# A change to a kernel

A Trainium2 kernel in raw Bass. Each change is traced through the code before it is run; then its result is given, and at the end why.

## The inputs

From the reference program:

~~~python
kernel_name = 'mk_recurrent_d1_jaxref_r8_89405d'
_drawn_inputs = setup_inputs
def setup_inputs(seed: int=0):
    np.random.seed(seed)
    _w = jnp.asarray
    def _L0_attn_setup():
        import jax, jax.numpy as jnp
        import numpy as np
        D = 128
        H = 16
        DH = D // H
        key = jax.random.key(seed)
        ks = jax.random.split(key, 7)
        s = 0.02
        return {'z': jax.random.normal(ks[0], (8, 128, D), dtype=jnp.float32), 'ln_w': jnp.ones((D,), dtype=jnp.float32), 'ln_b': jnp.zeros((D,), dtype=jnp.float32), 'W_qkv': jax.random.normal(ks[1], (D, 3 * D), dtype=jnp.float32) * s, 'b_qkv': jnp.zeros((3 * D,), dtype=jnp.float32), 'W_proj': jax.random.normal(ks[2], (D, D), dtype=jnp.float32) * s, 'b_proj': jnp.zeros((D,), dtype=jnp.float32)}
    _L0_attn_in = _L0_attn_setup()
    def _L0_ffn_setup():
        import jax, jax.numpy as jnp
        import numpy as np
        from jax import lax
        D = 128
        H = 512
        E = 8
        TOPK = 2
        key = jax.random.key(seed)
        ks = jax.random.split(key, 7)
        s = 0.02
        return {'x': jax.random.normal(ks[0], (2, 256, D), dtype=jnp.float32), 'W1': jax.random.normal(ks[1], (E, D, H), dtype=jnp.float32) * s, 'b1': jnp.zeros((E, H), dtype=jnp.float32), 'W2': jax.random.normal(ks[2], (E, H, D), dtype=jnp.float32) * s, 'b2': jnp.zeros((E, D), dtype=jnp.float32), 'Wr': jax.random.normal(ks[3], (D, E), dtype=jnp.float32) * s, 'br': jnp.zeros((E,), dtype=jnp.float32)}
    _L0_ffn_in = _L0_ffn_setup()
    _d = {'L0_attn_z': _L0_attn_in['z'], 'L0_attn_ln_w': _L0_attn_in['ln_w'], 'L0_attn_ln_b': _L0_attn_in['ln_b'], 'L0_attn_W_qkv': _L0_attn_in['W_qkv'], 'L0_attn_b_qkv': _L0_attn_in['b_qkv'], 'L0_attn_W_proj': _L0_attn_in['W_proj'], 'L0_attn_b_proj': _L0_attn_in['b_proj'], 'L0_ffn_W1': _L0_ffn_in['W1'], 'L0_ffn_b1': _L0_ffn_in['b1'], 'L0_ffn_W2': _L0_ffn_in['W2'], 'L0_ffn_b2': _L0_ffn_in['b2'], 'L0_ffn_Wr': _L0_ffn_in['Wr'], 'L0_ffn_br': _L0_ffn_in['br']}
    _x0 = _d['L0_attn_z']
    _d['L0_attn_z'] = jax.random.normal(jax.random.fold_in(jax.random.key(seed), 1), (4, 1024, 128), dtype=_x0.dtype)
    del _x0
    return _d
def setup_inputs(seed=0):
    import zlib
    import numpy as np
    out = dict(_drawn_inputs(seed))
    spreads = {'L0_attn_ln_w': (1.0, 0.6),
     'L0_attn_ln_b': (0.0, 0.8),
     'L0_attn_b_qkv': (0.0, 0.8),
     'L0_attn_b_proj': (0.0, 0.8),
     'L0_ffn_b1': (0.0, 0.8),
     'L0_ffn_b2': (0.0, 0.1),
     'L0_ffn_br': (0.0, 0.1)}
    factors = {'L0_attn_W_qkv': 8.0, 'L0_attn_W_proj': 8.0, 'L0_ffn_W1': 2.961, 'L0_ffn_W2': 2.671}
    for name, (base, spread) in spreads.items():
        noise = np.random.default_rng([zlib.crc32(name.encode()), seed]).standard_normal(out[name].shape)
        drawn = base * np.exp(spread * noise) if base else spread * noise
        out[name] = jnp.asarray(drawn.astype(out[name].dtype))
    for name, factor in factors.items():
        out[name] = (out[name] * factor).astype(out[name].dtype)
    return out
~~~

## The kernel

This version passes the check below. Parts that the changes do not touch are left out, as marked.

~~~python
from contextlib import ExitStack
import concourse.bass as bass
from concourse import mybir
ALU = mybir.AluOpType
ACT = mybir.ActivationFunctionType
AX = mybir.AxisListType
F32 = mybir.dt.float32
F32R = mybir.dt.float32r
BF16 = mybir.dt.bfloat16
I32 = mybir.dt.int32
P = 128
TG = 512
TT = TG // P
# ... lines 14 to 20 left out
class Chain:
    def __init__(self, eng, sem):
        self.eng, self.sem, self.n = eng, sem, 0
    def mark(self, ins):
        self.n += 1
        ins.then_inc(self.sem, 1)
# ... lines 27 to 37 left out
def attention_and_experts(nc, x, ln_w, ln_b, w_qkv, b_qkv, w_proj, b_proj, w1, b1, w2, b2, w_r, b_r, out):
    B, N, D = x.shape
    E, _, HID = w1.shape
    H = 16
    DH = D // H
    SCALE = float(DH) ** -0.5
    NG = B * N // TG
    HC = HID // P
    HT = E * HC
    KT = N // P
# ... lines 48 to 51 left out
    PAIRS = B * H // 2
    PB = H // 2
    QROWS = DH * SLOTS
    SROWS = QROWS + PARTS
    VR = DH + 1
# ... lines 57 to 64 left out
    assert D == P and N % TG == 0 and N // TG == 2 and HID % P == 0 and SROWS <= HALF
    x_g = x.rearrange("b (g t p) d -> (b g) p t d", p=P, t=TT)
    out_g = out.rearrange("b (g t p) d -> (b g) p t d", p=P, t=TT)
    q_dram = nc.dram_tensor("q_rows_dram", (B, D, SLOTS, N), BF16, kind="Internal").ap()
    k_dram = nc.dram_tensor("k_rows_dram", (B, D, SLOTS, N), BF16, kind="Internal").ap()
    w_dram = nc.dram_tensor("expert_w_dram", (NG, TT, E, P), F32, kind="Internal").ap()
    r_dram = nc.dram_tensor("rden_dram", (PAIRS, 2 * 2, TG), F32, kind="Internal").ap()
    m_dram = nc.dram_tensor("neg_max_dram", (PAIRS, 2, VC // NT, N), BF16, kind="Internal").ap()
    with ExitStack() as ctx:
# ... lines 74 to 77 left out
        xh = sb("xn_t_hi", [P, NG, TG], F32R)
        xl = sb("xn_t_lo", [P, NG, TG], F32R)
        ffn = sb("ffn_t", [P, NG, TG])
        v_sb = sb("v_sb", [P, B * KT, H, VR])
# ... lines 82 to 92 left out
        fs = lambda name, shape, dt=F32: sb(name, shape, dt, ffn_ctx)
        w1h = fs("w1_hi", [P, E, HID], F32R)
        w1l = fs("w1_lo", [P, E, HID], F32R)
        w2h = fs("w2_hi", [P, E, SC * D], F32R)
        w2l = fs("w2_lo", [P, E, SC * D], F32R)
        w2f = fs("w2_full", [P, E, D])
        wbc = fs("expert_w_bc", [P, WBR, TG])
        hh = fs("h_hi", [P, HR, TG], F32R)
        hl = fs("h_lo", [P, HR, TG], F32R)
        h32 = fs("h_split", [P, FR, TG])
        hf = fs("h_full", [P, 2, TG])
        prod = fs("prod", [P, 2, TG])
        acc = fs("acc", [P, TG])
        xz = fs("xz", [P, TT, D])
        xnT = fs("xn_t", [P, TG])
        znT = fs("zn_t", [P, TG])
# ... lines 109 to 115 stand in the diff
        mv = fs("mean_var", [P, TT, 2])
        nwt = fs("newton", [P, 7, TT])
        lg = fs("logits", [P, TT, E])
        top = fs("top8", [P, TT, 8])
        rt = fs("router", [P, 6, TT, E])
        rs = fs("router_sum", [P, 2, TT])
        wT = xnT[0:TT * E, 0:P]
# ... lines 123 to 126 left out
        v_raw = v_sb[:, KT:, :, :].rearrange("p t h r -> p (t h r)")
        att_ctx = ExitStack()
        ats = lambda name, shape, dt=F32: sb(name, shape, dt, att_ctx)
        p_sb = ats("p_ring", [P, PR, 2, 2, TG])
        wp_sb = ats("wp_sb", [P, D])
        o_sb = ats("o_sb", [P, 2, TG])
        heads = ats("heads_t", [P, NG, TG])
        rden_t = ats("rden_t", [P, 2, 2, TG])
        den = ats("den", [P, 2, 2 * 2 * TG // P])
        rden = ats("rden", [P, 2, 2 * 2 * TG // P])
        wp_last = ats("wp_last", [2 * DH, D])
        rden_last = ats("rden_last", [P, 2, 2, TT])
        msa = ats("msa", [P, 2, TT, 2 * DH])
        msaT = ats("msa_t", [2 * DH, 2, TG])
        y = ats("y", [P, NG, TG])
        x_out = ats("x_out", [P, NG, TT, D])
        att_ctx.close()
# ... lines 144 to 149 stand in the diff
        def scores_at(s):
            return second_bank if s == 1 else scores_bank[s % 2]
        early_bank = [bank[6], bank[7]]
        MAXES = [(p, t, c) for p in range(PAIRS) for t in range(NT) for c in range(2)]
        EARLY_PAIRS = 9
        EARLY = EARLY_PAIRS * 4 * NT + 2 * NT
        BLOCKS = PAIRS * KT
# ... lines 157 to 189 left out
        C_LNW, C_LNB, C_BQ, C_BK, C_BP = (HT + E + i for i in range(5))
        NROW = HT + E + 5
        BESIDE = NG - NG // B
        def col(i):
            return cols[:, i:i + 1]
        sems = {}
        def S(name):
            if name not in sems:
                sems[name] = sem("s_" + name)
            return sems[name]
        s_wbc = [sem(f"s_wbc{e}") for e in range(E)]
        def wait(eng, name, it, per, k):
            if isinstance(it, int):
                if it * per + k > 0:
                    eng.wait_ge(S(name), it * per + k)
            else:
                eng.wait_ge(S(name), it * per + k)
        def raw_slot(n):
            return n if n < RAW + RAW_V else n - RAW - RAW_V
        def raw(n):
            k = raw_slot(n)
            return w_raw[:, k, :] if k < RAW else v_raw[:, (k - RAW) * TG:(k - RAW + 1) * TG]
        def weights_lo(eng, n):
# ... lines 213 to 215 left out
            w = HID if n % 2 == 0 else SC * D
            eng.tensor_tensor(lo[:, e, :], raw(n)[:, 0:w], hi[:, e, :].bitcast(F32), ALU.subtract)\
                .then_inc(S("w_lo"), 1)
# ... lines 219 to 256 left out
        def expert_phase(experts, pre, first=None, extra=None, foremost=None):
            full = range(HT)
            extra = extra or {}
            for g in range(NG):
                now = {k: steps for k, steps in experts(g).items() if g or k not in AHEAD.values()}
# ... lines 262 to 270 left out
        def sp_weight(sp, n):
            e, slot = n // 2, raw_slot(n)
            if slot < n:
                sp.wait_ge(S("w_lo"), slot + 1)
# ... lines 275 to 277 left out
            else:
                sp.dma_start(dst[:, 0:SC * D].rearrange("p (c d) -> p c d", c=SC),
                             w2[e, 0:SC * P, :].rearrange("(c p) d -> p c d", p=P)).then_inc(S(f"w_raw{slot}"), 16)
        def sp_load_x(sp, g):
            wait(sp, "t2", g, 1, 0)
# ... lines 283 to 288 left out
        def sp_store_qk(sp, g):
            b, half = g // 2, g % 2
            tokens = slice(half * TG, (half + 1) * TG) if isinstance(g, int) else bass.ds(half * TG, TG)
# ... lines 292 to 311 left out
        def sp_rows(sp, p, q_to, k_to, name):
            b, slot = p // PB, p % 2
            for hh in range(2):
                h = 2 * (p % PB) + hh
                rows = slice(HALF * hh, HALF * hh + QROWS)
                for t, to in ((q_dram, q_to[rows, slot, :]),
                              (k_dram, k_to[rows, slot, hh, :] if k_to is k_m else k_to[rows, slot, :])):
                    rows_of = t[b].rearrange("(h d) s t -> h (d s) t", d=DH)[h]
# ... lines 320 to 331 left out
        def sp_heads(sp, p):
            b, slot = p // PB, p % 2
            sp.wait_ge(S("oe"), p + 1)
            for hh in range(2):
                h = 2 * (p % PB) + hh
                for a in range(2):
                    at = VC * (2 * hh + a)
                    sp.dma_start(heads[DH * h:DH * (h + 1), 2 * b + a, :], o_sb[at:at + DH, slot, :])\
                        .then_inc(S(f"o_st{slot}"), 16)
            n = TG // den.shape[2]
            sp.dma_start(den[:, slot, :], o_sb[DH:P:VC, slot, :].rearrange("a (n k) -> a n k", n=n))\
# ... lines 343 to 348 left out
        def sp_rden_in(sp, p):
# ... lines 350 to 353 left out
            for hh in range(2):
                h = 2 * (p % PB) + hh
                sp.dma_start(rden_t[DH * h:DH * (h + 1), b % 2, :, :].rearrange("r a t -> r (a t)"),
                             r_dram[p, 2 * hh:2 * hh + 2, :].rearrange("a t -> (a t)").partition_broadcast(DH))\
# ... lines 358 to 366 left out
        @block.sync
        def _(sp):
            sp_load_x(sp, 0)
            for r0, r1, src in ((0, HT, b1.rearrange("e (c p) -> (e c) p", p=P)), (HT, HT + E, b2),
                                (C_LNW, C_LNW + 1, ln_w.rearrange("(a p) -> a p", a=1)),
                                (C_LNB, C_LNB + 1, ln_b.rearrange("(a p) -> a p", a=1)),
                                (C_BQ, C_BQ + 2, b_qkv[0:2 * D].rearrange("(a p) -> a p", p=P)),
# ... lines 374 to 380 stand in the diff
            for n in (2, 3):
                sp_weight(sp, n)
            sp.dma_start(bv_bc[:, :], b_qkv[2 * D:3 * D].partition_broadcast(P)).then_inc(S("bv"), 16)
            sp.dma_start(w2f[:, :, :], w2.rearrange("e (c p) d -> p e c d", p=P)[:, :, SC, :]).then_inc(S("w2f"), 16)
            for n in range(4, RAW + RAW_V):
                sp_weight(sp, n)
            sp_load_x(sp, 1)
# ... lines 388 to 422 left out
            sp.dma_start(wp_last[:, :], w_proj[D - 2 * DH:D, :]).then_inc(S("wp"), 16)
# ... lines 424 to 454 left out
        def _(pool):
            pool.memset(nwt[:, 3, :], -0.5).then_inc(S("pool"), 1)
# ... lines 457 to 461 left out
            ch = Chain(pool, S("pool_own"))
            def pre(g):
                def rest(w):
                    def step():
                        wait(pool, ("qf", "kf")[w], g, 1, 1)
                        pool.tensor_tensor(qkf[:, w, :], qkf[:, w, :], qkp[:, w, 0, :], ALU.subtract)\
                            .then_inc(S("r1"), 1)
                    return step
                def third(w):
                    def step():
                        wait(pool, "p1", g, 2, w + 1)
# ... lines 473 to 480 stand in the diff
                if p > 1:
                    pool.wait_ge(S("mT"), p - 1)
                r = nm[:, slot, :, :]
                part = [nmp[:, slot, :, i, :] for i in range(PARTS)]
                ch.mark(pool.tensor_copy(part[0], r))
                ch.sync()
                ch.mark(pool.tensor_tensor(r, r, part[0], ALU.subtract))
                ch.sync()
                ch.mark(pool.tensor_copy(part[1], r))
                ch.end()
                pool.tensor_tensor(part[2], r, part[1], ALU.subtract).then_inc(S("nmp"), 1)
            def rsqrt(g, k):
                def step():
                    v, r, shift = nwt[:, 0, :], nwt[:, 1, :], nwt[:, 2, :]
                    if k == 1:
                        wait(pool, "mom", g, 1, 1)
                        ch.mark(pool.tensor_scalar(v, mv[:, :, 1], EPS, None, ALU.add))
                        ch.sync()
                        ch.mark(pool.tensor_tensor(r, v, nwt[:, 3, :], ALU.pow))
                        ch.sync()
                        ch.mark(pool.tensor_tensor(shift, mv[:, :, 0], r, ALU.mult))
                        ch.end()
                        pool.tensor_scalar(nwt[:, 5, :], shift, -1.0, None, ALU.mult).then_inc(S("nwt"), 1)
                    else:
                        ch.mark(pool.tensor_tensor(v, mv[:, :, 1], r, ALU.mult))
                        ch.sync()
                        ch.mark(pool.tensor_tensor(v, v, r, ALU.mult))
                        ch.sync()
                        ch.mark(pool.tensor_scalar(v, v, EPS, None, ALU.add))
                        ch.end()
                        pool.tensor_tensor(nwt[:, 4, :], v, nwt[:, 3, :], ALU.pow).then_inc(S("nwt"), 1)
                return step
            def experts(g):
                def add(e):
                    def step():
                        wait(pool, "stt", g, E, e + 1)
                        if e > 1:
                            wait(pool, "acc", g, E - 1, e - 1)
                        pool.tensor_tensor(acc[:, :], acc[:, :], prod[:, e % 2, :], ALU.add).then_inc(S("acc"), 1)
                    return step
                def low_h(i):
                    def step():
                        j = nth(i)
                        wait(pool, "h32", g, HS, j + 1)
                        before = chunk(j - HR) if j >= HR else chunk(j - HR + HS) - HT
                        wait(pool, "m2", g, HT, before + 1)
                        pool.tensor_tensor(hl[:, (g * HS + j) % HR, :], h32[:, (g * HS + j) % FR, :],
                                           hh[:, (g * HS + j) % HR, :].bitcast(F32), ALU.subtract)\
                            .then_inc(S("hl_p"), 1)
                    return step
                plan = {4 * e + 8: [add(e)] for e in range(1, E - 1)}
# ... lines 532 to 540 left out
            def value_ones():
                pool.wait_ge(S("w_lo"), 2 * E)
                pool.memset(v_sb[:, :, :, DH:VR], 1.0).then_inc(S("v_ones"), 1)
            def normalise_heads(b):
                last = b == B - 1
                rows = slice(0, D - 2 * DH) if last else slice(0, D)
# ... lines 547 to 549 left out
                for a in range(2):
                    g = 2 * b + a
                    pool.tensor_tensor(heads[rows, g, :], heads[rows, g, :], rden_t[rows, b % 2, a, :], ALU.mult)\
# ... lines 553 to 562 left out
            for p in range(EARLY_PAIRS, PAIRS):
                g = p - EARLY_PAIRS
                if g < NG:
                    pool.tensor_tensor(y[:, g, :], xh[:, g, :].bitcast(F32), xl[:, g, :].bitcast(F32),
                                       ALU.add).then_inc(S("xf"), 1)
# ... lines 568 to 572 left out
        def _(act):
            act.wait_ge(S("cols_t"), 1)
            act.activation(cols[:, 0:NROW], b7[:, 0:NROW], ACT.Copy).then_inc(S("cols"), 1)
            def weights_hi(n, half=None):
                e, slot = n // 2, raw_slot(n)
                hi = (w1h, w2h)[n % 2]
                w = (HID if n % 2 == 0 else SC * D)
# ... lines 580 to 582 left out
                i = act.activation(hi[:, e, at], raw(n)[:, at], ACT.Copy)
                if half != 0:
                    i.then_inc(S("w_hi"), 1)
            def pre(g):
                def normalise():
                    wait(act, "nwt", g, 2, 1)
                    for t in range(TT if g else ACT_TILES):
                        i = act.activation(xz[:, t, :], xz[:, t, :], ACT.Identity, scale=nwt[:, 1, t:t + 1],
                                           bias=nwt[:, 5, t:t + 1])
                    i.then_inc(S("xn"), 1)
                def x_t():
                    wait(act, "t1", g, 1, 1)
                    wait(act, "xl", g, 1, 0)
                    wait(act, "lg", g, 1, 0)
                    wait(act, "w_st", g, 16, 0)
                    act.activation(xnT[:, :], b5[:, :], ACT.Copy).then_inc(S("xnT"), 1)
                    act.activation(xh[:, g, :], b5[:, :], ACT.Copy).then_inc(S("xh"), 1)
                def z_t():
# ... lines 601 to 607 stand in the diff
                    wait(act, "nwt", g, 2, 2)
                    wait(act, "t1", g, 1, 1)
                    for t in range(TT):
                        i = act.activation(xz[:, t, :], xz[:, t, :], ACT.Copy, scale=nwt[:, 4, t:t + 1])
                    i.then_inc(S("zn"), 1)
                def qk(w):
                    def step():
                        wait(act, ("q", "k")[w], g, 1, 1)
                        wait(act, "qp", g, 2, w - 1)
                        if w == 0 and g > 1:
                            act.wait_ge(S("gated"), g - 1)
                        bk, bias = ((b5, C_BQ), (b6, C_BK))[w]
                        act.activation(qkf[:, w, :], bk[:, :], ACT.Identity, bias=col(bias))
                        wait(act, "qp_st", g, QP_ST, 0)
                        act.activation(qkp[:, w, 0, :], bk[:, :], ACT.Identity, bias=col(bias))\
                            .then_inc(S(("qf", "kf")[w]), 1)
                    return step
                def tanh():
                    wait(act, "dlt", g, 1, 1)
                    act.activation(rt[:, 1, :, :], rt[:, 0, :, :], ACT.Tanh, scale=0.5).then_inc(S("th"), 1)
                def w_t():
# ... lines 629 to 635 stand in the diff
                        wait(act, "h", g, HT, i + 1)
                        up = bank[i % 2][:, :]
                        if not split(i):
                            wait(act, "m2", g, HT, i + 1 - 2 * HC)
                            act.activation(hf[:, (i // HC) % 2, :], up, ACT.Gelu, bias=col(C_B1 + i))\
                                .then_inc(S("hf"), 1)
                            return
                        j = nth(i)
                        before = chunk(j - HR) if j >= HR else chunk(j - HR + HS) - HT
                        wait(act, "m2", g, HT, before + 1)
                        act.activation(hh[:, (g * HS + j) % HR, :], up, ACT.Gelu, bias=col(C_B1 + i))\
                            .then_inc(S("hh"), 1)
                        hl_done(act, g, chunk(j - FR) if j >= FR else chunk(j - FR + HS) - HT)
                        act.activation(h32[:, (g * HS + j) % FR, :], up, ACT.Gelu, bias=col(C_B1 + i))\
                            .then_inc(S("h32"), 1)
                    return step
                def gate():
                    wait(act, "acc", g, E - 1, E - 1)
                    act.wait_ge(S("qp"), 2 * (g + 2))
                    act.activation(gt, ffn[:, g, :], ACT.Tanh, scale=0.5).then_inc(S("gate"), 1)
# ... lines 656 to 668 left out
            def o_copy(p):
# ... lines 670 to 673 left out
                act.activation(o_sb[:, p % 2, :], o_bank[:, :], ACT.Copy).then_inc(S("oe"), 1)
            for n in range(BLOCKS):
                p, kt = divmod(n, KT)
                for a in range(2):
# ... lines 678 to 681 left out
                    act.activation(p_sb[:, n % PR, a, :, :].rearrange("p h t -> p (h t)"), scores_at(s),
                                   ACT.Exp, scale=SCALE).then_inc(S("P"), 1)
# ... lines 684 to 688 left out
            act.activation(msaT[:, 0, :], bank[0][0:2 * DH, :], ACT.Copy).then_inc(S("tmc_a"), 1)
        @block.tensor
        def _(pe):
            pe.wait_ge(S("ident"), 1)
            pe.wait_ge(S("rows"), 6 * 16)
            pe.transpose(b7[:, 0:NROW], rows[0:NROW, :], ident[0:NROW, 0:NROW]).then_inc(S("cols_t"), 1)
            def pre(g):
                def t1():
                    if g == 0:
                        pe.wait_ge(S("xn_v"), 1)
                    else:
                        wait(pe, "xn", g, 1, 1)
                    wait(pe, "wT", g, 1, 0)
                    for t in (range(TT) if g else [*range(ACT_TILES, TT), *range(ACT_TILES)]):
                        if g == 0 and t == 0:
                            pe.wait_ge(S("xn"), 1)
                        m = pe.transpose(b5[:, t * P:(t + 1) * P], xz[:, t, :], ident[:, :])
# ... lines 706 to 712 stand in the diff
                def logits():
                    wait(pe, "xh", g, 1, 1)
# ... lines 715 to 726 stand in the diff
                    pe.matmul(b6[:, :], wqkv_sb[:, D:2 * D], znT[:, :], start=True, stop=True).then_inc(S("k"), 1)
                def w_t():
                    wait(pe, "w", g, 1, 1)
                    wait(pe, "qf", g, 1, 1)
                    pe.transpose(b5[0:TT * E, 0:P], rt[:, 5, :, :].rearrange("p t e -> p (t e)"), ident[:, :])\
                        .then_inc(S("wt"), 1)
                def v():
                    wait(pe, "kf", g, 1, 1)
                    for t in range(TT):
# ... lines 736 to 742 stand in the diff
                        if i == 0:
                            wait(pe, "xl", g, 1, 1)
                        if isinstance(g, int) and g == 0 and i % HC == 0:
                            pe.wait_ge(S("w_lo"), 2 * (i // HC) + 1)
                        gelu_done(pe, g, i - 2)
                        e, c = i // HC, i % HC
                        o = bank[i % 2][:, :]
                        ws = slice(c * P, (c + 1) * P)
                        pe.matmul(o, w1l[:, e, ws], G(xh, g), start=True, stop=False)
                        pe.matmul(o, w1h[:, e, ws], G(xh, g), start=False, stop=False)
                        pe.matmul(o, w1h[:, e, ws], G(xl, g), start=False, stop=True).then_inc(S("h"), 1)
                    return step
                def down(i):
                    def step():
                        e, c = i // HC, i % HC
                        if c == 0:
                            wait(pe, "stt", g, E, e - 1)
                            if g == 0:
                                pe.wait_ge(S("w_lo"), 2 * e + 2)
                        o = bank[2 + e % 2][:, :]
                        ws = slice(c * D, (c + 1) * D)
                        if not split(i):
                            wait(pe, "hf", g, E, e + 1)
                            if isinstance(g, int) and g == 0 and e == 0:
                                pe.wait_ge(S("w2f"), 16)
                            pe.matmul(o, w2f[:, e, :], hf[:, e % 2, :], start=False, stop=True).then_inc(S("m2"), 1)
                            return
                        j = nth(i)
                        at = (g * HS + j) % HR
                        wait(pe, "hh", g, HS, j + 1)
                        pe.matmul(o, w2l[:, e, ws], hh[:, at, :], start=(c == 0), stop=False)
                        pe.matmul(o, w2h[:, e, ws], hh[:, at, :], start=False, stop=False)
                        hl_done(pe, g, i)
                        pe.matmul(o, w2h[:, e, ws], hl[:, at, :], start=False, stop=False).then_inc(S("m2"), 1)
                    return step
                plan = {i: [up(i)] for i in range(HT)}
                for i in range(HT):
                    plan.setdefault(i + 3, []).append(down(i))
                return plan
            def early_scores(m):
# ... lines 783 to 788 stand in the diff
                          k_m[:, p % 2, hh, c * TG:(c + 1) * TG], start=True, stop=True).then_inc(S("M"), 1)
            def max_scores(u):
                p, t, c, hh = SINGLES[u]
                if (t, c, hh) == (0, 0, 1):
                    pe.wait_ge(S(f"mst{p % 2}"), 64 * (p // 2 + 1))
                leads = u % TRIO == TRIO - 1 or u == issue_order(range(u - u % TRIO, u - u % TRIO + 2))[0]
                if u < TRIO and leads:
                    pe.wait_ge(S("R"), EARLY)
                    pe.wait_ge(S("vd"), NG)
# ... lines 798 to 800 left out
                pe.matmul(max_bank(u)[:, :], q_m[rows, p % 2, t * P:(t + 1) * P],
                          k_m[rows, p % 2, hh, c * TG:(c + 1) * TG], start=True, stop=True).then_inc(S("M"), 1)
            def scores(s, singles):
# ... lines 804 to 811 left out
                for hh in range(2):
                    rows = slice(HALF * hh, HALF * hh + SROWS)
                    i = pe.matmul(scores_at(s)[:, hh * TG:(hh + 1) * TG], k_s[rows, slot, kt * P:(kt + 1) * P],
                                  q_s[rows, slot, a * TG:(a + 1) * TG], start=True, stop=True)
# ... lines 816 to 831 left out
            def pv(n):
# ... lines 833 to 842 left out
                for hh in range(2):
                    for a in range(2):
                        at = VC * (2 * hh + a)
                        i = pe.matmul(o_bank[at:at + VR, :], v_sb[:, b * KT + kt, 2 * (p % PB) + hh, :],
# ... lines 847 to 855 left out
            def last_turn(a):
                pe.wait_ge(S("od"), 1)
                pe.wait_ge(S("P"), 2 * BLOCKS)
                for j in range(TT):
                    m = pe.transpose(bank[a][0:2 * DH, j * P:(j + 1) * P], msa[:, a, j, :], ident[:, :])
                m.then_inc(S("tm"), 1)
            def project(g):
# ... lines 863 to 867 left out
                rows = slice(0, D) if g < BESIDE else slice(0, D - 2 * DH)
# ... lines 869 to 923 left out
        def _(dve):
            ch = Chain(dve, S("dve_own"))
            def spread(t0, t1):
                def step():
                    for t in range(t0, t1):
                        i = dve.bn_stats(st1[:, t, :], xz[:, t, :])
                    ch.mark(i)
                return step
            def pre(g):
                def moments():
                    ch.sync()
                    wait(dve, "nwt", g, 2, 0)
# ... lines 936 to 938 left out
                def normalise_rest():
                    wait(dve, "nwt", g, 2, 1)
                    for t in range(ACT_TILES, TT):
                        i = dve.tensor_scalar(xz[:, t, :], xz[:, t, :], nwt[:, 1, t:t + 1], nwt[:, 5, t:t + 1],
                                              ALU.mult, ALU.add)
                    i.then_inc(S("xn_v"), 1)
                def x_here():
                    wait(dve, "x", g, 16, 16)
                def low_x():
                    wait(dve, "xh", g, 1, 1)
                    dve.tensor_tensor(G(xl, g), xnT[:, :], G(xh, g).bitcast(F32), ALU.subtract)\
                        .then_inc(S("xl"), 1)
                def router_top():
# ... lines 952 to 958 stand in the diff
                        i = dve.max(top[:, t, :], lg[:, t, :])
                    ch.mark(i)
                    ch.sync()
                    dve.tensor_tensor(rt[:, 0, :, :], lg[:, :, :], top[:, :, 0:1].broadcast_to([P, TT, E]),
                                      ALU.subtract).then_inc(S("dlt"), 1)
                    ch.mark(dve.tensor_tensor(rt[:, 2, :, :], lg[:, :, :], top[:, :, 1:2].broadcast_to([P, TT, E]),
                                              ALU.is_ge))
                def router_weights():
                    wait(dve, "th", g, 1, 1)
                    ch.mark(dve.tensor_scalar(rt[:, 3, :, :], rt[:, 1, :, :], 1.0, None, ALU.add))
                    ch.mark(dve.tensor_scalar(rt[:, 4, :, :], rt[:, 1, :, :], -1.0, 1.0, ALU.mult, ALU.add))
                    ch.sync()
                    ch.mark(dve.reciprocal(rt[:, 4, :, :], rt[:, 4, :, :]))
                    ch.sync()
                    ch.mark(dve.tensor_tensor(rt[:, 3, :, :], rt[:, 3, :, :], rt[:, 4, :, :], ALU.mult))
                def router_sum():
                    ch.sync()
                    ch.mark(dve.tensor_tensor(rt[:, 3, :, :], rt[:, 3, :, :], rt[:, 2, :, :], ALU.mult))
                    ch.sync()
                    ch.mark(dve.tensor_reduce(rs[:, 0, :], rt[:, 3, :, :], AX.X, ALU.add))
                    ch.sync()
                    ch.mark(dve.reciprocal(rs[:, 1, :], rs[:, 0, :]))
                def router_done():
                    ch.end()
                    wait(dve, "wt", g, 1, 0)
                    dve.tensor_tensor(rt[:, 5, :, :], rt[:, 3, :, :],
                                      rs[:, 1, :].unsqueeze(2).broadcast_to([P, TT, E]), ALU.mult)\
                        .then_inc(S("w"), 1)
                def second(w):
                    def step():
                        wait(dve, "r1", g, 2, w + 1)
                        dve.tensor_copy(qkp[:, w, 1, :], qkf[:, w, :]).then_inc(S("p1"), 1)
                    return step
                def values():
                    wait(dve, "v", g, 1, 1)
                    if g == 0:
                        dve.wait_ge(S("bv"), 16)
                    if g == 2:
                        dve.wait_ge(S("w_lo"), 2 * E)
                    dst = v_sb[:, g * TT:(g + 1) * TT, :, 0:DH] if isinstance(g, int) else \
                        v_sb[:, bass.ds(g * TT, TT), :, 0:DH]
# ... lines 1000 to 1008 stand in the diff
                        j = nth(i)
                        wait(dve, "h32", g, HS, j + 1)
                        before = chunk(j - HR) if j >= HR else chunk(j - HR + HS) - HT
                        wait(dve, "m2", g, HT, before + 1)
                        dve.tensor_tensor(hl[:, (g * HS + j) % HR, :], h32[:, (g * HS + j) % FR, :],
                                          hh[:, (g * HS + j) % HR, :].bitcast(F32), ALU.subtract)\
                            .then_inc(S("hl_v"), 1)
                    return step
                def combine(e):
                    def step():
                        wait(dve, "m2", g, HT, (e + 1) * HC)
                        if isinstance(g, int):
                            dve.wait_ge(s_wbc[e], 16 * (g + 1))
                        else:
                            dve.wait_ge(s_wbc[e], 16 * g + 16)
                        if e == 0:
                            wait(dve, "acc", g, E - 1, 0)
                        if e > 2:
                            wait(dve, "acc", g, E - 1, e - 2)
                        dst = prod[:, e % 2, :] if e else acc[:, :]
                        dve.scalar_tensor_tensor(dst, bank[2 + e % 2][:, :], col(C_B2 + e), wbc[:, e % WBR, :],
                                                 ALU.add, ALU.mult).then_inc(S("stt"), 1)
                    return step
                def total():
                    wait(dve, "stt", g, E, E)
                    wait(dve, "acc", g, E - 1, E - 2)
                    dve.tensor_tensor(G(ffn, g), acc[:, :], prod[:, (E - 1) % 2, :], ALU.add).then_inc(S("acc"), 1)
                def gated():
                    wait(dve, "gate", g, 1, 1)
                    dve.scalar_tensor_tensor(ffn[:, g, :], gt, 1.0, ffn[:, g, :], ALU.add, ALU.mult)\
# ... lines 1039 to 1047 left out
            def row_max(units):
# ... lines 1049 to 1057 left out
                if len(at) == 2:
                    dve.tensor_reduce(flat[:, at[0]:at[1] + 1:at[1] - at[0]],
                                      psum[:, 5 * TG:7 * TG].rearrange("p (u t) -> p u t", u=2), AX.X, ALU.max,
# ... lines 1061 to 1077 left out
                def step():
                    p, t, c, hh = ALL_SINGLES[m]
                    if p >= MXR and (t, c, hh) == (0, 0, 1):
                        dve.wait_ge(S("mn"), p - MXR + 1)
                    dve.wait_ge(S("M"), m + 1)
                    dve.tensor_reduce(mx[:, p % MXR, c, hh * NT + t:hh * NT + t + 1], early_bank[m % 2], AX.X, ALU.max,
                                      negate=True).then_inc(S("R"), 1)
                return step
# ... lines 1086 to 1092 stand in the diff
            for m in range(EARLY):
                passes.setdefault(EARLY_AT[m], []).append(early_max(m))
            for p in range(EARLY_PAIRS):
                beside.setdefault(EARLY_MIN[p], []).append(lambda p=p: half_min(p))
                beside.setdefault(EARLY_TURN[p], []).append(lambda p=p: max_turn(p))
            prepare_first(pre, experts, {9: lo([0]), 13: lo([1]), 14: lo([2]), 17: lo([3]), 27: lo([4]), 29: lo([5])}, AHEAD_V)
            expert_phase(experts, pre, first={2 * (n - 6) + 3: lo([n]) for n in range(6, 2 * E)}, extra=beside, foremost=passes)
# ... lines 1100 to 1105 left out
            def last_head_out():
                dve.wait_ge(S("ot"), 1)
                turned = o_bank[:, :].rearrange("p (j h a r) -> p h a j r", h=2, a=2, r=VC)
                dve.reciprocal(rden_last[:, :, :, :], turned[:, :, :, :, DH]).then_inc(S("rd"), 1)
                dve.wait_ge(S("rd"), PAIRS)
                for hh in range(2):
                    i = dve.tensor_tensor(msa[:, :, :, DH * hh:DH * (hh + 1)], turned[:, hh, :, :, 0:DH],
                                          rden_last[:, hh, :, :].unsqueeze(3).broadcast_to([P, 2, TT, DH]), ALU.mult)
                i.then_inc(S("od"), 1)
            def last_copy():
                dve.wait_ge(S("tm"), 2)
                dve.tensor_copy(msaT[:, 1, :], bank[1][0:2 * DH, :]).then_inc(S("tmc"), 1)
            def sum_y(g):
                wait(dve, "tp", 0, 0, g + 1)
                wait(dve, "xf", 0, 0, g + 1)
                dve.scalar_tensor_tensor(y[:, g, :], project_bank(g)[:, :], col(C_BP), y[:, g, :],
                                         ALU.add, ALU.add).then_inc(S("y"), 1)
            def gate_y(g):
                wait(dve, "gated", 0, 0, g + 1)
                wait(dve, "y", 0, 0, g + 1)
                dve.tensor_tensor(y[:, g, :], y[:, g, :], ffn[:, g, :], ALU.mult).then_inc(S("yg"), 1)
            def sum_gate(g):
# ... lines 1128 to 1132 left out
                dve.scalar_tensor_tensor(y[:, g, :], project_bank(g)[:, :], col(C_BP), ffn[:, g, :],
                                         ALU.add, ALU.mult).then_inc(S("yg"), 1)
            def finish(g):
# ... lines 1136 to 1139 left out
                dve.scalar_tensor_tensor(dst, y_bank(g)[:, :].rearrange("p (t d) -> p t d", d=D),
                                         0.5 if g < NG - 1 else 1.0, dst,
                                         ALU.mult, ALU.add).then_inc(S("ty"), 1)
# ... lines 1143 to 1146 left out
            dve.wait_ge(S("vd"), NG)
# ... lines 1148 to 1190 left out
~~~

## The check

Each version is built for the chip and then run in the instruction-level simulator with its race detector on. The run must end, and the outputs must be finite and agree with the reference within bounds. A version can fail by a data race, a semaphore race, a deadlock, NaN or inf, wrong values, a read of memory that it has not written, or a refusal by the build. The simulator fills memory that was never written with NaN and refuses most reads of bytes that still belong to an earlier tile.

## Change 1, to the kernel above

~~~diff
--- before.py
+++ after.py
@@ -109,7 +109,8 @@
         qkf = fs("qk_full", [P, 2, TG])
         qkp = fs("qk_parts", [P, 2, PARTS, TG], BF16)
         wqkv_sb = fs("wqkv_sb", [P, 3 * D])
-        wr_sb = fs("wr_sb", [P, E])
+        wvr_sb = fs("wvr_sb", [P, D + E])
+        wr_sb = wvr_sb[:, D:D + E]
         bv_bc = fs("bv_bc", [P, D])
         br_bc = fs("br_bc", [P, E])
         st1 = fs("bn_parts", [P, TT, 6])
@@ -144,6 +145,8 @@
         psum = ctx.enter_context(nc.psum_tensor("psum", [P, 8 * TG], F32))
         bank = [psum[:, i * TG:(i + 1) * TG] for i in range(8)]
         b5, b6, b7 = bank[5], bank[4], bank[7]
+        lv_at = 5 * TG - (D + E)
+        lv = psum[:, lv_at:lv_at + TT * (D + E)].rearrange("p (t c) -> p t c", c=D + E)
         scores_bank = [psum[:, 2 * i * TG:(2 * i + 2) * TG] for i in range(2)]
         o_bank = bank[4]
         second_bank = psum[:, 5 * TG:7 * TG]
@@ -374,7 +377,7 @@
                                 (C_BP, C_BP + 1, b_proj.rearrange("(a p) -> a p", a=1))):
                 sp.dma_start(rows[r0:r1, :], src).then_inc(S("rows"), 16)
             sp_weight(sp, 0)
-            sp.dma_start(wr_sb[:, :], w_r).then_inc(S("wr"), 16)
+            sp.dma_start(wr_sb, w_r).then_inc(S("wr"), 16)
             sp_weight(sp, 1)
             sp.dma_start(wqkv_sb[:, :], w_qkv).then_inc(S("wqkv"), 16)
             sp.dma_start(br_bc[:, :], b_r.partition_broadcast(P)).then_inc(S("br"), 16)
@@ -473,8 +476,11 @@
                         pool.tensor_tensor(qkp[:, w, 2, :], qkf[:, w, :], qkp[:, w, 1, :], ALU.subtract)\
                             .then_inc(S("qp"), 1)
                     return step
-                return {4: [rsqrt(g, 1)], 8: [rsqrt(g, 2)], 21: [rest(0)], 22: [rest(1)],
-                        25: [third(0)], 26: [third(1)]}
+                if g == 0:
+                    return {4: [rsqrt(g, 1)], 8: [rsqrt(g, 2)], 21: [rest(0)], 22: [rest(1)],
+                            25: [third(0)], 26: [third(1)]}
+                return {4: [rsqrt(g, 1)], 8: [rsqrt(g, 2)], 23: [rest(0)], 25: [rest(1)],
+                        27: [third(0)], 28: [third(1)]}
             def neg_parts(p):
                 slot = p % 2
                 pool.wait_ge(S("mn"), p + 1)
@@ -601,7 +607,9 @@
                     if isinstance(g, int) and g == 0:
                         act.wait_ge(S("cols"), 1)
                     wait(act, "t2", g, 1, 1)
-                    wait(act, "v", g, 1, 0)
+                    if g == 1:
+                        act.wait_ge(S("v"), 1)
+                    wait(act, "k", g, 1, 0)
                     act.activation(znT[:, :], b6[:, :], ACT.Identity, scale=col(C_LNW), bias=col(C_LNB))\
                         .then_inc(S("znT"), 1)
                 def z_scale():
@@ -629,7 +637,13 @@
                     wait(act, "wt", g, 1, 1)
                     wait(act, "w_st", g, 16, 0)
                     act.activation(wT, b5[0:TT * E, 0:P], ACT.Copy).then_inc(S("wT"), 1)
-                return {7: [normalise], 10: [x_t], 13: [z_scale], 15: [z_t], 17: [tanh], 19: [qk(0)], 21: [qk(1)], 23 if g else 27: [w_t]}
+                def value_weights():
+                    act.activation(wvr_sb[:, 0:D], wqkv_sb[:, 2 * D:3 * D], ACT.Copy, scale=col(C_LNW))\
+                        .then_inc(S("wv"), 1)
+                if g == 0:
+                    return {7: [normalise], 10: [x_t], 13: [z_scale], 15: [z_t], 17: [tanh], 19: [qk(0)], 21: [qk(1)],
+                            27: [w_t], 28: [value_weights]}
+                return {7: [normalise], 10: [x_t], 13: [z_scale], 18: [z_t, tanh], 21: [qk(0)], 23: [qk(1)], 25: [w_t]}
             def experts(g):
                 def gelu(i):
                     def step():
@@ -706,7 +720,8 @@
                     m.then_inc(S("t1"), 1)
                 def t2():
                     wait(pe, "zn", g, 1, 1)
-                    wait(pe, "vd", g, 1, 0)
+                    if g:
+                        pe.wait_ge(S("vd_first"), g)
                     for t in range(TT):
                         m = pe.transpose(b6[:, t * P:(t + 1) * P], xz[:, t, :], ident[:, :])
                     m.then_inc(S("t2"), 1)
@@ -715,12 +730,26 @@
                     if g == 0:
                         pe.wait_ge(S("wr"), 16)
                     for t in range(TT):
-                        m = pe.matmul(b5[:, t * E:(t + 1) * E], xnT[:, t * P:(t + 1) * P], wr_sb[:, :],
+                        m = pe.matmul(b5[:, t * E:(t + 1) * E], xnT[:, t * P:(t + 1) * P], wr_sb,
                                       start=True, stop=True)
                     m.then_inc(S("lg"), 1)
+                def logits_and_values():
+                    wait(pe, "xh", g, 1, 1)
+                    wait(pe, "kf", g, 1, 0)
+                    if g == 1:
+                        pe.wait_ge(S("wv"), 1)
+                        pe.wait_ge(S("vd"), 1)
+                    for t in range(TT):
+                        m = pe.matmul(lv[:, t, :], xnT[:, t * P:(t + 1) * P], wvr_sb[:, :], start=True, stop=True)
+                    m.then_inc(S("lg"), 1)
+                def value_bias():
+                    pe.matmul(b7[:, 0:D], col(C_LNB).broadcast_to([P, P]), wqkv_sb[:, 2 * D:3 * D],
+                              start=True, stop=True).then_inc(S("lnb_v"), 1)
                 def qk():
                     wait(pe, "znT", g, 1, 1)
                     wait(pe, "dlt", g, 1, 1)
+                    if g:
+                        pe.wait_ge(S("vd"), g + 1)
                     if g == 0:
                         pe.wait_ge(S("wqkv"), 16)
                     pe.matmul(b5[:, :], wqkv_sb[:, 0:D], znT[:, :], start=True, stop=True).then_inc(S("q"), 1)
@@ -736,7 +765,9 @@
                         m = pe.matmul(b6[:, t * P:(t + 1) * P], znT[:, t * P:(t + 1) * P], wqkv_sb[:, 2 * D:3 * D],
                                       start=True, stop=True)
                     m.then_inc(S("v"), 1)
-                return {9: [t1], 12: [logits], 15: [t2], 18: [qk], 21 if g else 26: [w_t], 25: [v]}
+                if g == 0:
+                    return {9: [t1], 12: [logits], 15: [t2], 18: [qk], 26: [w_t], 25: [v], 27: [value_bias]}
+                return {9: [t1], 12: [logits_and_values], 17: [t2], 20: [qk], 23: [w_t]}
             def experts(g):
                 def up(i):
                     def step():
@@ -783,6 +814,8 @@
                 p, t, c, hh = ALL_SINGLES[m]
                 if (t, c, hh) == (0, 0, 1):
                     pe.wait_ge(S(f"mst{p % 2}"), 64 * (p // 2 + 1))
+                if m == 1:
+                    pe.wait_ge(S("bvn"), 1)
                 if m > 1:
                     pe.wait_ge(S("R"), m - 1)
                 pe.matmul(early_bank[m % 2][:, :], q_m[:, p % 2, t * P:(t + 1) * P],
@@ -952,7 +985,7 @@
                     wait(dve, "lg", g, 1, 1)
                     if g == 0:
                         dve.wait_ge(S("br"), 16)
-                    ch.mark(dve.tensor_tensor(lg[:, :, :], b5[:, 0:TT * E].rearrange("p (t e) -> p t e", e=E),
+                    ch.mark(dve.tensor_tensor(lg[:, :, :], lv[:, :, D:D + E] if g else b5[:, 0:TT * E].rearrange("p (t e) -> p t e", e=E),
                                               br_bc[:, :].unsqueeze(1).broadcast_to([P, TT, E]), ALU.add))
                     ch.sync()
                     for t in range(TT):
@@ -1000,9 +1033,33 @@
                     dve.tensor_tensor(dst, b6[:, :].rearrange("p (t h d) -> p t h d", h=H, d=DH),
                                       bv_bc[:, :].rearrange("p (h d) -> p h d", h=H).unsqueeze(1)
                                       .broadcast_to([P, TT, H, DH]), ALU.add).then_inc(S("vd"), 1)
+                def values_of(t0, t1):
+                    def step():
+                        if t0 == 0:
+                            wait(dve, "lg", g, 1, 1)
+                            wait(dve, "nwt", g, 2, 2)
+                            if g == 1:
+                                dve.wait_ge(S("bvn"), 1)
+                            if g == 2:
+                                dve.wait_ge(S("w_lo"), 2 * E)
+                        for t in range(t0, t1):
+                            i = dve.scalar_tensor_tensor(
+                                v_sb[:, g * TT + t, :, 0:DH], lv[:, t, 0:D].rearrange("p (h d) -> p h d", h=H),
+                                nwt[:, 4, t:t + 1], bv_bc[:, :].rearrange("p (h d) -> p h d", h=H), ALU.mult, ALU.add)
+                        i.then_inc(S("vd_first" if t0 == 0 else "vd"), 1)
+                    return step
+                def value_bias():
+                    dve.wait_ge(S("lnb_v"), 1)
+                    dve.wait_ge(S("vd"), 1)
+                    dve.tensor_tensor(bv_bc[:, :], b7[:, 0:D], bv_bc[:, :], ALU.add).then_inc(S("bvn"), 1)
+                if g:
+                    return {0: [x_here, spread(0, 1)], 1: [spread(1, 4)], 3: [moments], 12: [low_x],
+                            14: [values_of(0, 1), router_top], 15: [values_of(1, TT)],
+                            17: [router_weights], 18: [router_sum], 19: [router_done],
+                            26: [second(0)], 27: [second(1)]}
                 return {7: [] if g else [normalise_rest], 0: [x_here, spread(0, 1)], 1: [spread(1, 4)], 3: [moments], 12: [low_x], 15: [router_top],
                         17: [router_weights], 18: [router_sum], 19: [router_done],
-                        24: [second(0)], 25: [second(1)], 28: [values]}
+                        24: [second(0)], 25: [second(1)], 28: [values], 29: [value_bias]}
             def experts(g):
                 def low_h(i):
                     def step():
@@ -1086,7 +1143,7 @@
             def lo(ns):
                 return [lambda n=n: weights_lo(dve, n) for n in ns]
             def o_zero():
-                dve.wait_ge(S("vd"), NG)
+                dve.wait_ge(S("kf"), NG)
                 dve.memset(o_bank[:, :], 0.0).then_inc(S("o_zero"), 1)
             beside = {(NG - 1) * HT + 2: [o_zero]}
             passes = {}
~~~

### Trace

1. The hunks, in order.
 - SBUF: `wr_sb` becomes columns 128:136 of the new `wvr_sb` [128,136].
 - PSUM: new view `lv`, starting at element 5*512-136 = 2424.
 - SP: the `wr` DMA targets the view.
 - Pool: the q/k remainder steps for g>0 move to 23, 25, 27, 28.
 - ACT: `z_t` waits `v` only for g=1, and waits `k`. New `value_weights` increments `wv`. `z_t` and `tanh` sit at 18, with `qk` at 21 and 23.
 - PE: `t2` waits `vd_first`. New `logits_and_values` writes `lv`. New `value_bias` writes b7. `qk` waits `vd`. `early_scores(1)` waits `bvn`.
 - DVE: logits come from `lv`. New `values_of` and `value_bias`, with increments `vd_first`, `vd` and `bvn`. `o_zero` waits `kf`.

2. Geometry of `lv`. Tile t=0 covers elements 2424..2559, the last 136 columns of bank 4 (`b6`). Tiles 1, 2 and 3 cover 2560..2695, 2696..2831 and 2832..2967, all in bank 5 (`b5`). Each matmul output is 136 fp32 inside one bank, so the one-bank rule holds. Every matmul has start and stop set and nothing accumulates across them, so cleared written-bits do no harm.

3. Arithmetic. The old value is `znT.T @ Wv + bv`, with zn = xn*nwt4 and znT = zn*ln_w + ln_b. Therefore v = nwt4 * (xn @ (ln_w*Wv)) + ln_b@Wv + bv. `value_weights` scales row d of Wv by `col(C_LNW)`, which is per partition d. `value_bias` on PE uses `col(C_LNB).broadcast_to([P, P])` as stationary, giving ln_b@Wv on all 128 output partitions. DVE adds it into `bv_bc` once. `scalar_tensor_tensor` multiplies by `nwt[:, 4, t:t + 1]` and adds `bv_bc`. The values agree. The instruction has one PSUM tensor input, which is legal for VectorE.

4. First writers. `wvr_sb[:, D:]` is loaded by the `wr` DMA, awaited by PE in g=0. `wvr_sb[:, 0:D]` is written by ACT at step 28 of g=0, and PE waits `wv` >= 1 at g=1. ACT reads `wqkv_sb` there with no wait of its own, but its earlier `qk(0)` waited `q` >= 1, which PE gives after `wqkv` >= 16. `cols` is ACT's own early product, and PE saw `znT` >= 1 before `value_bias`. These are ordered.

5. Bias and b7. DVE `value_bias` waits `lnb_v` >= 1 and `vd` >= 1, so the g=0 `values` has finished reading `bv_bc`. `values_of` at g=1 waits `bvn` >= 1. The odd early bank is bank 7; `early_scores(1)` waits `bvn`, and later odd m follow it on PE. Closed.

6. znT reuse. At g=1, `z_t` waits `v` >= 1 and `k` >= 1; at g=2 it waits `k` >= 2, and at g=7 `k` >= 7. For g>=1 the only znT readers are the q and k matmuls, with k last. Closed by `wait(act, "k", g, 1, 0)`.

7. Bank 5 for g>=1. `t1` waits `wT` >= g. `logits_and_values` waits `xh` >= g+1, after ACT's two reads of b5. `qk` overwrites b5 after `dlt` >= g+1 and `vd` >= g+1. `vd` counts 1 from g=0 and 1 per later group from `values_of(1, TT)`, hence 2 at g=1 and 8 at g=7. The b5 readers are covered.

8. Bank 4 before `lv[:,0]`. PE waits `kf` >= g, so ACT's two reads of the previous k are finished. At g=1 it also waits `vd` >= 1 for the g=0 values in b6. Closed.

9. Bank 4 after `lv[:,0]`. Question: which DVE reads must end before `t2` overwrites all 512 columns of b6? There are two. `values_of(0, 1)` reads elements 2424..2551. `router_top` reads `lv[:, :, D:D + E]`, whose t=0 part is elements 2552..2559, bank 4 columns 504..511. DVE has `14: [values_of(0, 1), router_top]`, values first. The increment `vd_first` rides on the values instruction, ahead of the logits read.

10. PE `t2` at step 17 has `wait(pe, "zn", g, 1, 1)` and `pe.wait_ge(S("vd_first"), g)`. For g=1, `vd_first` reaches 1 when `values_of(0, 1)` ends, with the logits add still to start. `zn` comes from ACT `z_scale`, which waits `nwt` and `t1` and nothing from `router_top`. `dlt` is awaited by ACT `tanh` at 18 and PE `qk` at 20, both later. The transpose with t=3 writes columns 384..511, including 504..511. At g=4 and g=7 the sequence is the same, with `vd_first` 4 and 7.

11. Could expert traffic supply the order? `down(12)` at PE step 15 waits `stt` for `combine(1)`, whose inputs end with `down(7)` at step 10. The next such wait is `down(16)` at step 19, too late. `hl_done(pe, g, i)` in `down(13)` at 16 could demand a DVE `low_h` issued after `router_top`. Pool's `add(2)` at 16 waits `combine(2)` and might pass an order on through `hl_p`. The split of `low_h` between Pool and DVE, the body of `hl_done` and the order inside a step are left out. No printed line states that order, although the dense pipeline makes an incidental one quite possible.

12. If unordered, the pair is a PE write against a VectorE read of one bank, all quadrants. The Trainium skill's PSUM page calls that a collision unless a semaphore separates it, and the same bytes are touched as well.

13. `nwt[:, 4, :]` is read by DVE after `nwt` >= 2g+2. Pool rewrites it only after the next `mom`, issued by DVE after `values_of`. The cross-group reuse closes.

14. Remaining: `v_sb` tiles from 8 on wait `w_lo` >= 16 at g=2. `o_zero` waits `kf` >= 8, after the last ACT read of b6. DVE step 17 waits `th`, made at ACT step 18 behind `z_t`, hence behind `t2`. `t2` needs DVE only up to step 14, so these pre steps form no cycle; the expert steps between them are partly hidden. SBUF growth is 512 bytes per partition.

15. Weighing: arithmetic, bias, bank 5 and znT reuse hold. The exposed place is columns 504..511 of bank 4, where `t2` is released by `vd_first` before `router_top` has read the t=0 logits. Hidden expert waits could order it. The forecast is a data race on that bank, with real uncertainty from the omitted `hl_done`.

Verdict before the run: it fails with a data race (chance of passing: 42 in 100).

### Result

The version failed with a data race.

~~~text
PsumBankConflict: PSUM bank conflict (core 0): PE WRITE(psum) and the earlier DVE READ(psum) both use PSUM bank 4, partitions 0-31, and nothing orders them: the earlier instruction is DVE instruction #59 and engine PE is only synchronized with DVE instructions through #58.
Prior Instruction I-12568 : DVE TensorTensor wait:S[s_lg]>=2 out=[dt.float32@logits_set:[[32, 128], [1, 32]]] in=[dt.float32@psum_set+2552:[[4096, 128], [136, 4], [1, 8]], dt.float32@br_bc_set:[[8, 128], [0, 4], [1, 8]]] op=AluOpType.add  update:S[s_dve_own]++1
Current Instruction I-5377 :  PE Matmult wait:S[s_vd_first]>=1 out=[dt.float32@psum_set+2048:[[4096, 128], [1, 128]]] in=[dt.float32@ident_set:[[128, 128], [1, 128]], dt.float32@xz_set:[[512, 128], [1, 128]]] start_tensor_calc=True stop_tensor_calc=True is_transpose=True tile_size=(128, 128) tile_position=(0, 0) 
~~~

## Trying a fix

Steps 9 and 10 found it: the DVE add behind `s_lg` >= 2 reads psum+2552 in bank 4 as instruction #59, while the PE transpose at psum+2048 waits `s_vd_first` >= 1, reaching only #58. The repair tried here puts that increment behind the logits read.

~~~diff
--- before.py
+++ after.py
@@ -1055,5 +1055,5 @@
                 if g:
                     return {0: [x_here, spread(0, 1)], 1: [spread(1, 4)], 3: [moments], 12: [low_x],
-                            14: [values_of(0, 1), router_top], 15: [values_of(1, TT)],
+                            14: [router_top, values_of(0, 1)], 15: [values_of(1, TT)],
                             17: [router_weights], 18: [router_sum], 19: [router_done],
                             26: [second(0)], 27: [second(1)]}
~~~

With `router_top` first, its `ch.sync()` sees the logits add finished before `values_of(0, 1)` gives `vd_first`, so `t2` follows both bank 4 readers for every g>=1. Both steps already wait for `lg`, and `router_top` needs nothing from the values, so no count or cycle is added. The risk is a second fault behind this one, in the moved steps around `z_t`, `tanh` and Pool's thirds, whose expert neighbours are partly left out. Chance of passing: 77 in 100.

The patched version passed the check.

The run confirms that moving `router_top` ahead clears the message; it was not run on a chip. The patch cures the fault. It orders more than needed: `vd_first` now follows `router_top`'s maxima, subtraction and comparison too, so their overlap with `t2` is given up. A wait of `t2` on `dlt` would be another place. That `ch.sync()` sees the add finished rests on the left-out body of `Chain`.

## Why change 1 failed

The rule is on the Trainium skill's PSUM page: two engines on one bank and quadrant need a semaphore between them, whatever bytes each touches. Before the change the logits lay in `b5` alone, which `qk` overwrites only after `dlt`, and `t2` waited `vd` for the values in `b6`. On a chip an overlap in time raises `PSUM_COLLISION` and can give wrong reads.

The trace in hindsight. The forecast of a data race was right. Steps 9 and 10 decided it, and they hold: `vd_first` "rides on the values instruction, ahead of the logits read", and `t2` waits for nothing later.

Step 10 followed the t=3 transpose, where the bytes overlap. The message names a transpose that writes the first 128 columns of the bank, so there the conflict is of the bank alone.

Step 11 left open whether hidden `low_h` and `hl_done` lines order the pair, and the message settles that for g=1: "nothing orders them". With one swap the patched version passed, so the geometry and the value arithmetic of steps 2 and 3 met the check as well.

To carry over. When a view is laid across a PSUM bank boundary and a new semaphore releases the bank to PE, list every read touching that bank, including the few columns read through the wider view, and check that the increment sits on or behind the last of them, or that another wait of PE covers the reads it leaves out.
